# A change to a kernel

A Trainium2 kernel in Tile. Each change is traced through the code before it is run; then its result is given, and at the end why.

## The kernel

This version passes the check below. Parts that the changes do not touch are left out, as marked.

~~~python
from contextlib import ExitStack
import concourse.bass as bass
import concourse.tile as tile
from concourse import mybir
from concourse._compat import with_exitstack
F32 = mybir.dt.float32
I32 = mybir.dt.int32
AF = mybir.ActivationFunctionType
OP = mybir.AluOpType
AX = mybir.AxisListType
P = 128
D = 128
H = 2
C = D // H
MSG = 64
TD = 32
ED = TD + MSG
GT = 4
GE = GT * P
LOG_GE = 9
RW = MSG + 3
# ... lines 22 to 34 left out
T = 8
CE = T * P
NN = P // H
NC = 105
EW = ED + 1
MID = P // 2 - 1
BITS = 8
EC = ED + 2 * BITS
FW = 1 + D + EC
# ... lines 44 to 48 left out
def general(ctx: ExitStack, tc: tile.TileContext, x, src, dst, edge_attr_64, edge_weight, node_vec,
            time_w, time_b, conv1, conv2, bn_g, bn_b, out):
    nc = tc.nc
    N = x.shape[0]
    E = src.shape[0]
    NB = -(-N // P)
    NP = NB * P
    NF = N // P
    NR = N - NF * P
    EP = next(p for p in range(P, 0, -1) if E % p == 0)
    EC = E // EP
    G = E // GE + NB
    const = ctx.enter_context(tc.tile_pool(name="const", bufs=1))
    dram = ctx.enter_context(tc.tile_pool(name="dram", bufs=1, space=bass.MemoryType.DRAM))
# ... lines 63 to 72 left out
    ident = const.tile([P, P], F32, name="ident")
    nc.vector.tensor_scalar(ident, jp, 0.0, None, op0=OP.is_equal)
    before = const.tile([P, P], F32, name="before")
    nc.vector.tensor_scalar(before, jp, 0.0, None, op0=OP.is_gt)
    ones = const.tile([P, P], F32, name="ones")
    nc.vector.memset(ones, 1.0)
    row = const.tile([P, 1], F32, name="row")
    nc.gpsimd.iota(row, pattern=[[0, 1]], base=0, channel_multiplier=1, allow_small_or_imprecise_dtypes=True)
    row1 = const.tile([P, 1], F32, name="row1")
    nc.vector.tensor_scalar(row1, row, 1.0, None, op0=OP.add)
    def bcast(name, ap, n):
        t = const.tile([P, n], F32, name=name)
        nc.sync.dma_start(t, bass.AP(tensor=ap.tensor, offset=ap.offset, ap=[[0, P], [1, n]]))
# ... lines 86 to 92 left out
    dsti = op.tile([EP, EC], I32, name="dsti")
    nc.sync.dma_start(dsti, dst.rearrange("(p j) -> p j", j=EC))
    srci = op.tile([EP, EC], I32, name="srci")
    nc.sync.dma_start(srci, src.rearrange("(p j) -> p j", j=EC))
    ew = op.tile([EP, EC], F32, name="ew")
    nc.sync.dma_start(ew, edge_weight.rearrange("(p j) -> p j", j=EC))
# ... lines 99 to 109 left out
    for c, w in ((1, conv1), (2, conv2)):
# ... lines 111 to 114 left out
        for i, m in enumerate("kvs"):
            nc.sync.dma_start(wkvs[:, i, :], w["W" + m])
            b = w["b" + m]
            nc.sync.dma_start(bkvs[:, i, :], bass.AP(tensor=b.tensor, offset=b.offset, ap=[[0, P], [1, D]]))
# ... lines 119 to 124 left out
    tw = bcast("tw", time_w, TD)
    tb = bcast("tb", time_b, TD)
# ... lines 127 to 130 left out
    step = RW * GT * (-(-64 // GT))
    zeros = op.tile([P, step], F32, name="zeros")
    nc.gpsimd.memset(zeros, 0.0)
    for s in range(0, span, step):
        n = min(step, span - s)
        nc.scalar.dma_start(flat[:, s:s + n], zeros[:, :n])
    hi_i = op.tile([EP, EC], I32, name="hi_i")
    nc.vector.tensor_scalar(hi_i, dsti, 7, None, op0=OP.arith_shift_right)
    lo_i = op.tile([EP, EC], I32, name="lo_i")
    nc.vector.tensor_scalar(lo_i, dsti, P - 1, None, op0=OP.bitwise_and)
    hi = op.tile([EP, EC], F32, name="hi")
    nc.vector.tensor_copy(hi, hi_i)
    lo1 = op.tile([EP, EC], F32, name="lo1")
    nc.vector.tensor_scalar(lo1, lo_i, 1.0, None, op0=OP.add)
    srcf = op.tile([EP, EC], F32, name="srcf")
    nc.vector.tensor_copy(srcf, srci)
    with tc.tile_pool(name="ow", bufs=2) as ow, tc.tile_pool(name="ops", bufs=1, space=bass.MemoryType.PSUM) as ops:
        per = op.tile([EP, NB], F32, name="per")
        for b in range(NB):
            oh = ow.tile([EP, EC], F32, name="oh")
            nc.vector.tensor_scalar(oh, hi, float(b), None, op0=OP.is_equal, op1=OP.add, accum_out=per[:, b:b + 1])
# ... lines 152 to 156 left out
        nc.vector.tensor_scalar(ng_i, tot, float(GE - 1), None, op0=OP.add)
# ... lines 158 to 162 left out
        nc.vector.tensor_tensor_scan(sgi, ones[:, :NB], ng, 0.0, OP.mult, OP.add)
# ... lines 164 to 166 left out
        nc.vector.scalar_tensor_tensor(off, sg[:EP], float(GE), pre, op0=OP.mult, op1=OP.add)
# ... lines 168 to 171 left out
        for b in range(NB):
            nc.vector.scalar_tensor_tensor(blk, gi, sg[:, b:b + 1], blk, op0=OP.is_ge, op1=OP.add)
        rows = const.tile([P, G], I32, name="rows")
        nc.vector.tensor_scalar(rows, blk, float(P), row, op0=OP.mult, op1=OP.add)
        same = const.tile([P, G], F32, name="same")
# ... lines 177 to 180 left out
        posf = op.tile([EP, EC], F32, name="posf")
        nc.vector.memset(posf, -1.0)
        for b in range(NB):
            oh = ow.tile([EP, EC], F32, name="oh")
            nc.vector.tensor_scalar(oh, hi, float(b), None, op0=OP.is_equal)
            run = ow.tile([EP, EC], F32, name="run")
            nc.vector.tensor_tensor_scan(run, ones[:EP, 0:1].to_broadcast([EP, EC]), oh, off[:, b:b + 1],
                                         OP.mult, OP.add)
            hit = ow.tile([EP, EC], F32, name="hit")
            nc.vector.tensor_mul(hit, run, oh)
            nc.vector.tensor_add(posf, posf, hit)
        pos = op.tile([EP, EC], I32, name="pos")
        nc.vector.tensor_copy(pos, posf)
    skip = const.tile([P, NB, D], F32, name="skip")
    def project(c, b0, n, hT, kv_d, qt_d, work, psum):
        wq, bqs, wkvs, bkvs, _ = wt[c]
# ... lines 197 to 212 left out
    with tc.tile_pool(name="pw", bufs=2) as pw, tc.tile_pool(name="pps", bufs=2, space=bass.MemoryType.PSUM) as pps:
        for b0 in range(0, NB, 4):
            n = min(4, NB - b0)
            pt = pps.tile([P, GE], F32, name="pt")
            for i in range(n):
                nc.tensor.transpose(pt[:, i * P:(i + 1) * P], xall[:, b0 + i, :], ident)
            xt = pw.tile([P, GE], F32, name="xt")
            nc.scalar.copy(xt[:, :n * P], pt[:, :n * P])
            project(1, b0, n, xt[:, :n * P], kv1_d, qt1_d, pw, pps)
    ecols = max(j for j in range(1, 26) if EC % j == 0)
    ea3 = edge_attr_64.rearrange("(p j) d -> p j d", j=EC)
    with tc.tile_pool(name="rw", bufs=3) as rwp:
        for j0 in range(0, EC, ecols):
# ... lines 226 to 231 left out
            for j in range(ecols):
                s = nc.gpsimd.indirect_dma_start(
                    out=rec_d, out_offset=bass.IndirectOffsetOnAxis(ap=pos[:, j0 + j:j0 + j + 1], axis=0),
                    in_=r[:, j, :], in_offset=None)
                tc.declare_no_dep(s.ins, group="records", reason="each edge has a slot of its own")
                tc.add_to_no_dep_group("records", s.ins)
    order.close()
    srcs = const.tile([P, G, GT], I32, name="srcs")
    dloc = const.tile([P, G, GT], F32, name="dloc")
    def encode(r, kv, work):
        def t3(name):
            return work.tile([P, GT, TD], F32, name=name)
        shape = [P, GT, TD]
# ... lines 245 to 250 left out
        nc.vector.tensor_scalar(k, arg, INV_2PI, ROUND, op0=OP.mult, op1=OP.add)
        nc.vector.tensor_scalar(k, k, ROUND, None, op0=OP.subtract)
        for part in (PI_A, PI_B, PI_C):
            nc.vector.scalar_tensor_tensor(arg, k, -part, arg, op0=OP.mult, op1=OP.add)
# ... lines 255 to 258 left out
        for a in COS[-2:0:-1]:
            nc.vector.scalar_tensor_tensor(h, h, a, z, op0=OP.add, op1=OP.mult)
        nc.scalar.activation(r[:, :, :TD], h, AF.Copy, bias=COS[0])
    def conv(c, kv_d, qt_d, agg_d):
        we = wt[c][4]
        w = 2 * D + (c == 1)
        with ExitStack() as cs:
            load = cs.enter_context(tc.tile_pool(name=f"load{c}", bufs=3))
            work = cs.enter_context(tc.tile_pool(name=f"work{c}", bufs=3))
            state = cs.enter_context(tc.tile_pool(name=f"state{c}", bufs=2))
            p_tr = cs.enter_context(tc.tile_pool(name=f"p_tr{c}", bufs=3, space=bass.MemoryType.PSUM))
            p_s = cs.enter_context(tc.tile_pool(name=f"p_s{c}", bufs=2, space=bass.MemoryType.PSUM))
            p_pt = cs.enter_context(tc.tile_pool(name=f"p_pt{c}", bufs=2, space=bass.MemoryType.PSUM))
            p_av = cs.enter_context(tc.tile_pool(name=f"p_av{c}", bufs=1, space=bass.MemoryType.PSUM))
# ... lines 273 to 278 left out
            def front(g):
                rowsg = rows[:, g:g + 1]
                eat = load.tile([ED, GE], F32, name="eat")
                if c == 1:
                    r = load.tile([P, GT, TD + RW], F32, name="r")
                    nc.sync.dma_start(r[:, :, TD:], rec_d[g * GE:(g + 1) * GE, :].rearrange("(t p) d -> p t d", p=P))
                    nc.vector.tensor_copy(srcs[:, g, :], r[:, :, ED + 1])
# ... lines 286 to 288 left out
                qt = load.tile([P, P], F32, name="qt")
                nc.gpsimd.indirect_dma_start(out=qt, out_offset=None, in_=qt_d,
                                             in_offset=bass.IndirectOffsetOnAxis(ap=rowsg, axis=0))
                kv = load.tile([P, GT, w], F32, name="kv")
                for t in range(GT):
                    nc.gpsimd.indirect_dma_start(out=kv[:, t, :], out_offset=None, in_=kv_d,
                                                 in_offset=bass.IndirectOffsetOnAxis(ap=srcs[:, g, t:t + 1], axis=0))
                if c == 1:
                    encode(r, kv, work)
                    pe = p_tr.tile([P, GE], F32, name="pe", tag="tr")
                    for t in range(GT):
                        nc.tensor.transpose(pe[:ED, t * P:(t + 1) * P], r[:, t, :ED], ident)
# ... lines 301 to 309 left out
                for t in range(GT):
                    nc.tensor.transpose(pk[:, t * P:(t + 1) * P], kve[:, t, 0, :], ident)
# ... lines 312 to 314 left out
                for t in range(GT):
                    nc.tensor.transpose(pd[:, t * P:(t + 1) * P], dloc[:, g, t:t + 1].to_broadcast([P, P]), ident)
# ... lines 317 to 319 left out
            def back(g, qt, kve, kt, mask):
                nonlocal m, den, acc
                rowsg = rows[:, g:g + 1]
                s = work.tile([P, H, GE], F32, name="s")
                top = work.tile([P, H], F32, name="top")
                for h in range(H):
                    ps = p_s.tile([P, GE], F32, name="ps")
                    nc.tensor.matmul(ps, qt[h * C:(h + 1) * C, :], kt[h * C:(h + 1) * C, :], start=True, stop=True)
                    nc.vector.tensor_tensor_reduce(s[:, h, :], ps, mask, 1.0, MASKED, OP.add, OP.max,
                                                   top[:, h:h + 1])
                mp = work.tile([P, H], F32, name="mp")
                nc.vector.tensor_scalar(mp, m, same[:, g:g + 1], fresh[:, g:g + 1], op0=OP.mult, op1=OP.add)
# ... lines 332 to 337 left out
                keep = work.tile([P, H], F32, name="keep")
                nc.scalar.activation(keep, drop, AF.Exp)
                nc.vector.tensor_scalar(keep, keep, same[:, g:g + 1], None, op0=OP.mult)
                sums = work.tile([P, H], F32, name="sums")
                pv = p_av.tile([P, H, C], F32, name="pv")
                for h in range(H):
                    nc.scalar.activation(s[:, h, :], s[:, h, :], AF.Exp, bias=neg[:, h:h + 1],
                                         accum_out=sums[:, h:h + 1])
                    pp = p_pt.tile([P, GT, P], F32, name="pp")
                    for t in range(GT):
                        nc.tensor.transpose(pp[:, t, :], s[:, h, t * P:(t + 1) * P], ident)
                    pt = work.tile([P, GT, P], F32, name="pt")
                    nc.scalar.copy(pt, pp)
                    for t in range(GT):
                        nc.tensor.matmul(pv[:, h, :], pt[:, t, :], kve[:, t, 1, h * C:(h + 1) * C],
# ... lines 353 to 355 left out
                nc.vector.tensor_mul(den, old, keep)
# ... lines 357 to 359 left out
                nc.vector.tensor_mul(acc, old, keep[:, :, None].to_broadcast([P, H, C]))
# ... lines 361 to 367 left out
                nc.gpsimd.indirect_dma_start(out=agg_d, out_offset=bass.IndirectOffsetOnAxis(ap=rowsg, axis=0),
                                             in_=res, in_offset=None)
# ... lines 370 to 374 left out
    with ExitStack() as bs:
        one = bs.enter_context(tc.tile_pool(name="bn1", bufs=1))
        pw = bs.enter_context(tc.tile_pool(name="bnw", bufs=2))
        pps = bs.enter_context(tc.tile_pool(name="bnp", bufs=2, space=bass.MemoryType.PSUM))
        hT = one.tile([P, NP], F32, name="hT")
        for b0 in range(0, NB, 4):
# ... lines 381 to 384 left out
            pt = pps.tile([P, GE], F32, name="pt")
            for i in range(n):
                nc.tensor.transpose(pt[:, i * P:(i + 1) * P], a[:, i, :], ident)
            nc.scalar.copy(hT[:, b0 * P:(b0 + n) * P], pt[:, :n * P])
        mu = one.tile([P, 1], F32, name="mu")
        nc.vector.tensor_reduce(mu, hT[:, :N], AX.X, OP.add)
# ... lines 391 to 395 left out
        nc.vector.tensor_scalar(var, var, 1.0 / N, EPS, op0=OP.mult, op1=OP.add)
# ... lines 397 to 401 left out
        for b0 in range(0, NB, 4):
# ... lines 403 to 407 left out
    with tc.tile_pool(name="ln", bufs=2) as ln:
        nb = 7
        for b0 in range(0, NB, nb):
# ... lines 411 to 417 left out
            nc.vector.tensor_reduce(mean, y, AX.X, OP.add)
# ... lines 419 to 423 left out
            nc.vector.tensor_reduce(var, sq, AX.X, OP.add)
            nc.vector.tensor_scalar(var, var, 1.0 / D, EPS, op0=OP.mult, op1=OP.add)
# ... lines 426 to 435 left out
def load_features(nc, pl, mw, x, node_vec):
    N = x.shape[0]
    NF = N // P
    NR = N - NF * P
    xall = pl.xall = pl.hT[:, :NF * D].rearrange("p (b d) -> p b d", d=D)
    pl.cuts = list(zip(range(0, NF, 12), [*range(12, NF, 12), NF]))
    for b0, b1 in pl.cuts:
# ... lines 443 to 450 left out
def pass_features(nc, pl, mw, dram, N):
    NF = pl.xall.shape[1]
    pl.xv_d = dram.tile([N, 1 + D], F32, name="xv_d")
    rows = mw.tile([P, NF, 1 + D], F32, name="fxrows", bufs=1)
    nc.vector.tensor_copy(rows[:, :, 0], pl.times)
    to = pl.xv_d[:NF * P, :].rearrange("(p b) d -> p b d", b=NF)
    for i, (b0, b1) in enumerate(pl.cuts):
        (nc.scalar.copy if i % 2 else nc.vector.tensor_copy)(rows[:, b0:b1, 1:], pl.xall[:, b0:b1])
        nc.sync.dma_start(to[:, b0:b1], rows[:, b0:b1])
        yield
    if N > NF * P:
        nc.sync.dma_start(pl.xv_d[NF * P:N, :], pl.rest[:N - NF * P])
def room(nc, pl, const, c, w, brief=None):
    brief = brief or const
    wq, wk = (brief.tile([P, D], F32, name=f"{name}{c}") for name in ("fwq", "fwk"))
    web, ws = (const.tile([P, D], F32, name=f"{name}{c}") for name in ("fwe", "fws"))
    bq, bk = (const.tile([P, 1], F32, name=f"{name}{c}") for name in ("fbq", "fbk"))
    nc.gpsimd.memset(web[:32], 0.0)
    pl.raw[c] = (wq, wk, web, bq, bk)
    pl.web[c] = web
    pl.ws[c] = ws
    return ((wq, w["Wq"]), (wk, w["Wk"]), (web[P - EW:P - 1], w["We"]), (bq, w["bq"].rearrange("(p a) -> p a", a=1)),
            (bk, w["bk"].rearrange("(p a) -> p a", a=1)), (web[P - 1:], w["bv"].rearrange("(a d) -> a d", a=1)),
# ... lines 474 to 478 left out
def broadcast(nc, const, name, ap, n):
    t = const.tile([P, n], F32, name=name)
    nc.sync.dma_start(t, bass.AP(tensor=ap.tensor, offset=ap.offset, ap=[[0, P], [1, n]]))
    return t
def load_others(nc, pl, const, conv2, bn_g, bn_b):
    for i, (to, ap) in enumerate(pl.later):
        nc.sync.dma_start(to, ap)
        if i % 2:
            yield
    pl.bs2 = broadcast(nc, const, "fbs2", conv2["bs"], D)
    yield
    pl.bng = load_column(nc.sync, const, "fbng", bn_g)
    pl.bnb = load_column(nc.sync, const, "fbnb", bn_b)
    yield
def matrices(nc, pl, c, const, bank, brief=None):
    wq, wk, web, bq, bk = pl.raw[c]
    turned = []
    for i, w in enumerate((wq, wk, web)):
        pt = bank()
        nc.tensor.transpose(pt, w, pl.ident)
        t = (brief or const).tile([P, P], F32, name=f"ftr{c}{i}")
        if i < 2:
            nc.scalar.copy(t, pt)
        else:
            nc.vector.memset(t, 0.0)
            nc.vector.tensor_copy(t[:, :ED], pt[:, P - EW:P - 1])
            nc.vector.tensor_copy(t[:, ED:EW], bk)
        turned.append(t)
        yield
    wqt, wkt, wett = turned
    for i, kt in enumerate((wkt, wett)):
        for h in range(H):
# ... lines 511 to 519 left out
            pl.mats[c].append((a, b))
            yield
    if c == 0:
        pl.mats[c].append((pl.ws[0], pl.bs1))
def codes(nc, pl, const, mw, bank):
# ... lines 525 to 529 left out
    nc.vector.tensor_scalar(cn[:, ED + BITS:EC], bits, 0.0, APART, op0=OP.is_equal, op1=OP.mult)
    pt = bank()
    nc.tensor.transpose(pt, cn, pl.ident)
    pl.code = const.tile([P, P], F32, name="fcode")
    nc.vector.tensor_copy(pl.code, pt)
def tables(nc, pl, c, fT, b0, work, bank):
    o = work.tile([P, GE, H, 3 - c], F32, name="fo", tag="fo", bufs=1)
    for i, (a, b) in enumerate(pl.mats[c]):
# ... lines 538 to 543 left out
        else:
            nc.vector.scalar_tensor_tensor(
                o[:, :, i - H, 1].rearrange("p (b n) -> p b n", n=P), pg.rearrange("p (b n) -> p b n", n=P), b,
                pl.code[:, None, :].to_broadcast([P, GE // P, P]), op0=OP.add, op1=OP.add)
        if i == len(pl.mats[c]) - 1:
            nc.scalar.dma_start(pl.tab_d[c][:, b0 * GE:(b0 + 1) * GE], o)
        yield
def turn_features(nc, pl, mp, N):
    xT, xall = pl.xT, pl.xall
    NF = xall.shape[1]
    nc.vector.memset(xT[:, N:], 0.0)
    lanes = xT[:, :NF * P].rearrange("d (p b) -> d b p", b=NF)
    for b0 in range(0, NF, 4):
        n = min(4, NF - b0)
        px = mp.tile([P, 4, P], F32, name="fpx")
        for i in range(n):
            nc.tensor.transpose(px[:, i], xall[:, b0 + i], pl.ident)
        eng = nc.scalar.copy if b0 // 4 % 2 else nc.vector.tensor_copy
        eng(lanes[:, b0:b0 + n], px[:, :n])
    if N > NF * P:
        px = mp.tile([P, 4, P], F32, name="fpx")
        nc.tensor.transpose(px[:, 0], pl.rest[:, 1:], pl.ident)
        nc.vector.tensor_copy(xT[:, NF * P:N], px[:, 0, :N - NF * P])
@with_exitstack
def ordered(ctx: ExitStack, tc: tile.TileContext, pl, x, dst, edge_attr_64, conv2, bn_g, bn_b, out):
    nc = tc.nc
    N = x.shape[0]
    E = dst.shape[0]
    NP = pl.NP
    hT = pl.hT
    ident, wv, web, tw, tb = pl.ident, pl.wv, pl.web, pl.tw, pl.tb
    const = ctx.enter_context(tc.tile_pool(name="fconst", bufs=1))
    dram = ctx.enter_context(tc.tile_pool(name="fdram", bufs=1, space=bass.MemoryType.DRAM))
    h_d = dram.tile([N, D], F32, name="h_d")
    hn_d = dram.tile([N, D], F32, name="hn_d")
    at_round = [0]
    stats = const.tile([P, -(-N // GE), 6], F32, name="fstats")
    res_d = dram.tile([NP, D], F32, name="res_d")
    enc_d = dram.tile([NC, P, T * TD], F32, name="enc_d")
    et_d = dram.tile([NC, EC, CE], F32, name="et_d")
    xT = pl.xT = const.tile([P, NP], F32, name="fxT")
    def first(k):
        return max(0, N - NN * (NC - k)), min(N - 1 if k == NC - 1 else N - NN, NN * k)
    base = N - 2 * NN
    tail_d = dram.tile([3 * NN, D], F32, name="tail_d")
    qpi = const.tile([P, 1], F32, name="qpi")
# ... lines 590 to 596 stand in the diff
        work = cs.enter_context(tc.tile_pool(name=f"fwork{c}", bufs=2))
        small = cs.enter_context(tc.tile_pool(name=f"fsmall{c}", bufs=3))
        lnp = cs.enter_context(tc.tile_pool(name="fln", bufs=2)) if c else None
        p_tr = cs.enter_context(tc.tile_pool(name=f"fp_tr{c}", bufs=3, space=bass.MemoryType.PSUM))
        p_s = cs.enter_context(tc.tile_pool(name=f"fp_s{c}", bufs=3, space=bass.MemoryType.PSUM))
        p_a = cs.enter_context(tc.tile_pool(name=f"fp_a{c}", bufs=1, space=bass.MemoryType.PSUM))
        p_o = cs.enter_context(tc.tile_pool(name=f"fp_o{c}", bufs=1, space=bass.MemoryType.PSUM))
        pl.bank = lambda: p_tr.tile([P, GE], F32, name="fpg", tag="tr")
        together = mybir.DependencyInfo(mybir.DependencyClass.Sync, mybir.DependencyReason.DATA)
        ets = [pl.xT[:EC, i * CE:(i + 1) * CE] for i in range(AHEAD + 2)]
        ch = {}
        norm = [None, None, None]
        done = []
        def fetch(k):
            s = ch[k] = Plan()
# ... lines 612 to 617 stand in the diff
            if c:
                nc.vector.memset(f[:, :, D + EW:1 + D + EW], 1.0)
            else:
                bits = small.tile([P, T, BITS], I32, name="fbits")
                nc.vector.tensor_tensor(bits, pl.dsts[:, :, k:k + 1].to_broadcast([P, T, BITS]),
                                        pl.bitm[:, None, :].to_broadcast([P, T, BITS]), OP.bitwise_and)
                nc.vector.tensor_scalar(f[:, :, D + EW:D + EW + BITS], bits, 0.0, None, op0=OP.is_equal)
                nc.vector.tensor_copy(f[:, :, D + EW + BITS:], bits)
            s.tab = load.tile([P, NN * H, 3 - c], F32, name="ftab")
            nc.sync.dma_start(s.tab, pl.tab_d[c][:, bass.ds(s.nb, NN)].rearrange("p n h w -> p (n h) w"))
            if c:
                s.z = load.tile([P, T, TD], F32, name="fz", bufs=AHEAD)
                nc.sync.dma_start(s.z, enc_d[k].rearrange("p (t d) -> p t d", d=TD))
                s.et = ets[k % len(ets)]
# ... lines 632 to 644 stand in the diff
            s = ch[k]
            if not args:
                args.append(work.tile([P, 2, T, TD], F32, name="farg"))
            arg = args[0][:, len(args) - 1]
            args.append(k)
            rel = work.tile([P, T], F32, name="frel")
            turn = work.tile(shape, F32, name="fturns", bufs=1)
            nc.vector.tensor_sub(rel, s.f[:, :, 0], pl.ew[:, :, k])
            nc.vector.tensor_mul(arg, rel[:, :, None].to_broadcast(shape), tw[:, None, :].to_broadcast(shape))
            nc.vector.tensor_add(arg, arg, tb[:, None, :].to_broadcast(shape))
            nc.vector.tensor_scalar(turn, arg, INV_2PI, 0.25, op0=OP.mult, op1=OP.add)
            nc.vector.tensor_scalar(turn, turn, ROUND, ROUND, op0=OP.add, op1=OP.subtract)
            for part in (PI_A, PI_B, PI_C):
                nc.vector.scalar_tensor_tensor(arg, turn, -part, arg, op0=OP.mult, op1=OP.add)
            nc.vector.tensor_scalar(arg, arg, -3 * HALF_PI, HALF_PI, op0=OP.max, op1=OP.min)
        def sine():
            arg, *of = args
            args.clear()
            z = work.tile([P, 2, T, TD], F32, name="fzs")
            nc.scalar.activation(z[:, :len(of)], arg[:, :len(of)], AF.Sin, bias=qpi)
            turned.extend((k, z[:, i]) for i, k in enumerate(of))
        def settle(k):
            s = ch[k]
            nc.vector.tensor_copy(s.f[:, :, 1 + D + TD:D + EW], s.msg)
        def place():
            for k, z in turned:
                nc.vector.tensor_copy(ch[k].f[:, :, 1 + D:1 + D + TD], z)
                nc.sync.dma_start(enc_d[k].rearrange("p (t d) -> p t d", d=TD), z)
            turned.clear()
        def turn_in(k, u):
            s = ch[k]
            if u == 0:
# ... lines 677 to 688 stand in the diff
                nc.scalar.copy(s.ft[:, u * GE:(u + 1) * GE], px)
            if c:
# ... lines 691 to 697 stand in the diff
        def score(k, u):
            s = ch[k]
            if u == 0:
                s.ps = []
# ... lines 702 to 709 stand in the diff
            for u in range(2):
                nc.vector.tensor_reduce(low[:, u:u + 1], s.ps[u], AX.X, OP.min)
            s.bias = small.tile([P, 1], F32, name="fm")
            nc.vector.tensor_scalar(s.bias, low[:, 0:1], HIGHEST, low[:, 1:2], op0=OP.min, op1=OP.min)
        def weigh(k):
            s = ch[k]
            s.s = work.tile([P, CE], F32, name="fs")
            for u in range(2):
                nc.scalar.activation(s.s[:, u * GE:(u + 1) * GE], s.ps[u], AF.Exp, bias=s.bias, scale=-1.0)
        def turn_weights(k):
            s = ch[k]
            s.pt = work.tile([P, CE], F32, name="fpt")
            for u in range(2):
# ... lines 723 to 735 stand in the diff
            nc.vector.tensor_scalar(inv, s.pa[:, D + ED:], 1e-30, None, op0=OP.max)
            nc.vector.reciprocal(inv, inv)
            s.a = small.tile([P, D + EW], F32, name="fa")
            nc.vector.tensor_scalar(s.a, s.pa, inv, None, op0=OP.mult)
        def normalise(k):
            rows = ch[k].f[:, :, 1:1 + D]
            for i, op in enumerate((OP.mult, OP.add)):
                nc.vector.tensor_tensor(rows, rows, pl.spread[:, None, i].to_broadcast([P, T, D]), op)
            nc.vector.tensor_scalar(rows, rows, 0.0, None, op0=OP.max)
        def finish_turn(k):
            s = ch[k]
            s.po = p_o.tile([P, 2, P], F32, name="fpo")
            nc.tensor.transpose(s.po[:, 0], s.a[:, :D], ident)
            nc.tensor.transpose(s.po[:, 1], s.a[:, EW:], ident)
            s.at = small.tile([P, 2, P], F32, name="fat")
            nc.vector.tensor_copy(s.at, s.po)
        def apply(k):
            s = ch[k]
# ... lines 754 to 766 stand in the diff
            if c == 0:
                res = small.tile([P, NN], F32, name="fres")
                heads = po[:, 0].rearrange("p (n h) -> p n h", h=H)
                for h in range(H):
                    r = slice(h * C, (h + 1) * C)
                    nc.vector.tensor_add(res[r], heads[r, :, h], s.tab[r, ::H, 2])
                nc.sync.dma_start(hT[:, bass.ds(s.nb, NN)], res)
                return
            k0 = max(i for i in STARTS if i <= k)
            g = k - k0
            n = next(i for i in (*STARTS, NC) if i > k) - k0
            if g == 0:
                norm[:] = [lnp.tile([NN, LG, D], F32, name="fy"), lnp.tile([NN, LG], F32, name="fvar"), []]
            y, var, where = norm
            where.append(s.nb)
            res = small.tile([NN, D], F32, name="fres")
            mean = small.tile([NN, 1], F32, name="fmean")
            nc.vector.scalar_tensor_tensor(res, po[:NN, 0], 1.0, s.r, op0=OP.mult, op1=OP.add, accum_out=mean)
            nc.vector.tensor_scalar(mean, mean, -1.0 / D, None, op0=OP.mult)
            nc.vector.tensor_scalar(y[:, g], res, mean, None, op0=OP.add)
            sq = small.tile([NN, D], F32, name="fsq")
            nc.scalar.activation(sq, y[:, g], AF.Square, accum_out=var[:, g:g + 1])
            if g == n - 1:
                nc.vector.tensor_scalar(var[:, :n], var[:, :n], 1.0 / D, EPS, op0=OP.mult, op1=OP.add)
                nc.scalar.activation(var[:, :n], var[:, :n], AF.Sqrt)
                nc.vector.reciprocal(var[:, :n], var[:, :n])
                for i, at_ in enumerate(where):
                    done.append((k0 + i, at_, y[:, i], var[:, i:i + 1]))
        def store(j, at, rows, scale):
            o = small.tile([NN, D], F32, name="fout")
            nc.scalar.activation(o, rows, AF.Copy, scale=scale)
            if j < NC - 1:
                nc.sync.dma_start(out[bass.ds(at, NN), :], o)
            if j > NC - 3:
                nc.sync.dma_start(tail_d[bass.ds(at - base, NN), :], o)
        def pull(gen, n):
            for _ in range(n):
                next(gen, None)
        with cs, tc.manual_schedule():
            for k in range(-AHEAD, NC + 3):
                def on(j):
# ... lines 808 to 816 stand in the diff
                    turn_weights(k - 1)
                place()
                if on(k - 2):
                    divide(k - 2)
                if on(k):
                    score(k, 1)
                if on(k):
                    lowest(k)
                if on(k - 2):
                    finish_turn(k - 2)
                if on(k + 1):
                    turn_in(k + 1, 0)
                if on(k - 1):
                    gather_sums(k - 1)
                if on(k):
                    weigh(k)
                if on(k + 1):
                    turn_in(k + 1, 1)
                if on(k - 2):
                    apply(k - 2)
                if on(k + 2):
                    settle(k + 2)
                for j in (k + 2,) if k < SINGLE else (k + 2, k + 3) if k == SINGLE else (k + 3,):
                    if c == 0 and on(j):
# ... lines 841 to 846 stand in the diff
                if on(k - 2):
                    finish(k - 2)
                if len(args) == 3 or args and k == NC - 4:
                    sine()
                if c and on(k):
                    if k < RAW:
                        normalise(k)
                    nc.vector.tensor_copy(ch[k].f[:, :, 1 + D:1 + D + TD], ch[k].z)
                for _ in range(min(len(done), 2 if k > NC - 12 else 1)):
                    store(*done.pop(0))
            at_round[0] = 2 * NC
            for _ in extra:
                pass
            for rows in done:
                store(*rows)
    NT = NP // GE
    with tc.tile_pool(name="fpw", bufs=2) as pw:
        with tc.tile_pool(name="ftp", bufs=3, space=bass.MemoryType.PSUM) as mp, tc.manual_schedule():
            turn_features(nc, pl, mp, N)
        def pass_rows(b0):
            r0 = b0 * GE
            n = min(GE, N - r0)
            rows = turned_rows(b0)
            nc.vector.bn_stats(stats[:, b0], hT[:, r0:r0 + n])
            yield
            put_rows(h_d, b0, rows)
            yield
        def turned_rows(b0):
            r0 = b0 * GE
            n = -(-min(GE, N - r0) // P)
            pt = pl.bank().rearrange("p (b d) -> p b d", d=P)
            for i in range(n):
                nc.tensor.transpose(pt[:, i], hT[:, r0 + i * P:r0 + (i + 1) * P], ident)
            rows = pw.tile([P, GE // P, P], F32, name="fhr", tag="rows", bufs=3)
            nc.vector.tensor_copy(rows[:, :n], pt[:, :n])
            return rows
        def put_rows(to, b0, rows):
            r0 = b0 * GE
            n = min(GE, N - r0)
            full = n // P
            if full:
                nc.sync.dma_start(to[r0:r0 + full * P, :].rearrange("(b p) d -> p b d", p=P), rows[:, :full])
            left = n - full * P
            for a, b in ((0, left // 16 * 16), (left // 16 * 16, left)):
                if a < b:
                    nc.sync.dma_start(to[r0 + full * P + a:r0 + full * P + b, :], rows[a:b, full])
        def rest():
# ... lines 894 to 897 left out
            for b0 in range(1, NT):
                yield from tables(nc, pl, 0, xT[:, b0 * GE:(b0 + 1) * GE], b0, pw, lambda: pl.bank())
                for _ in range(2):
                    next(others, None)
                    yield
            yield from others
            for b0 in range(-(-N // GE)):
                while at_round[0] < 3 + max(k for k in range(NC) if first(k)[0] < (b0 + 1) * GE):
                    yield
                yield from pass_rows(b0)
        conv(0, rest())
        moments = const.tile([P, 2], F32, name="fmom")
        nc.vector.bn_aggr(moments, stats)
        std = const.tile([P, 1], F32, name="fstd")
        nc.vector.tensor_scalar(std, moments[:, 1:], EPS, None, op0=OP.add)
        nc.scalar.activation(std, std, AF.Sqrt)
        scale = pl.scale = const.tile([P, 1], F32, name="fscale")
        nc.vector.reciprocal(scale, std)
        nc.vector.tensor_mul(scale, scale, pl.bng)
        shift = pl.shift = const.tile([P, 1], F32, name="fshift")
        nc.vector.tensor_mul(shift, scale, moments[:, 0:1])
        nc.vector.tensor_sub(shift, pl.bnb, shift)
        def residual(b0):
            r0 = b0 * GE
            xr = pw.tile([P, 4, D], F32, name="fxr", tag="rows", bufs=3)
            n = min(GE, N - r0)
            full = n // P
            if full:
                nc.scalar.dma_start(xr[:, :full], x[r0:r0 + full * P, :].rearrange("(b p) d -> p b d", p=P))
            if full < 4:
                nc.vector.memset(xr[:, full:], 0.0)
                nc.scalar.dma_start(xr[:n - full * P, full], x[r0 + full * P:N, :])
            yield
            pg = pl.bank().rearrange("p (b d) -> p b d", d=D)
            for i in range(4):
                nc.tensor.matmul(pg[:, i], hT[:, r0 + i * P:r0 + (i + 1) * P], pl.ws[1], start=True, stop=True)
            nc.vector.tensor_add(xr, xr, pg)
            nc.vector.tensor_add(xr, xr, pl.bs2[:, None, :].to_broadcast([P, 4, D]))
            nc.scalar.dma_start(res_d[r0:r0 + GE, :].rearrange("(b p) d -> p b d", p=P), xr)
        def block(b0):
            res = residual(b0)
            next(res)
            yield from tables(nc, pl, 1, hT[:, b0 * GE:(b0 + 1) * GE], b0, pw, lambda: pl.bank())
            next(res, None)
            yield
# ... lines 943 to 952 stand in the diff
            relu(0)
            for _ in block(0):
                pass
            diag = const.tile([P, 2, P], F32, name="fdiag")
            spread = pl.spread = const.tile([P, 2, P], F32, name="fspread")
            pb = pp.tile([P, 2, P], F32, name="fpb", bufs=1)
            for i, col in enumerate((scale, shift)):
                nc.vector.tensor_scalar(diag[:, i], ident, col, None, op0=OP.mult)
                nc.tensor.matmul(pb[:, i], pl.ones, diag[:, i], start=True, stop=True)
            nc.vector.tensor_copy(spread, pb)
        def rest():
            for b0 in range(1, NT):
                yield from block(b0)
                yield
                yield
        conv(1, rest(), first_blocks)
    nc.sync.dma_start(out[N - NN:N, :], tail_d[NN:2 * NN, :])
@with_exitstack
def tile_gnn_resnorm(ctx: ExitStack, tc: tile.TileContext, x, src, dst, edge_attr_64, edge_weight, node_vec,
                     time_w, time_b, conv1, conv2, bn_g, bn_b, out):
    nc = tc.nc
    N = x.shape[0]
    E = src.shape[0]
    step = -(-E // NC)
    keep = ctx.enter_context(tc.tile_pool(name="keep", bufs=1))
    made = ctx.enter_context(tc.tile_pool(name="made", bufs=1, space=bass.MemoryType.DRAM))
    nbs = keep.tile([1, NC], I32, name="nbs")
    sls = keep.tile([1, NC], I32, name="sls")
    oki = keep.tile([1, 1], I32, name="oki")
    got = Plan()
    with tc.tile_pool(name="plan", bufs=1) as pl, tc.tile_pool(name="planw", bufs=2) as mw, \
            tc.tile_pool(name="planp", bufs=2, space=bass.MemoryType.PSUM) as pp, tc.manual_schedule():
        R = NC - 1
        win = pl.tile([R, P], I32, name="win")
        for r0, r1 in ((0, R // 16 * 16), (R // 16 * 16, R)):
            nc.sync.dma_start(win[r0:r1], bass.AP(tensor=dst.tensor, offset=dst.offset + step * (r0 + 1) - MID,
                                                  ap=[[step, r1 - r0], [1, P]]))
        NP = got.NP = -(-(N + NN) // GE) * GE
        got.hT = keep.tile([P, NP], F32, name="fhT")
        nc.gpsimd.memset(got.hT[:, N:], 0.0)
        got.rest = keep.tile([P, 1 + D], F32, name="fxrest")
        got.raw, got.web, got.ws, got.mats = {}, {}, {}, ([], [])
        got.tab_d = [made.tile([P, NP, H, 3 - c], F32, name=f"tab{c}_d") for c in (0, 1)]
        x0 = pl.tile([P, GE // P, D], F32, name="fx0")
        for i, (to, ap) in enumerate(room(nc, got, keep, 0, conv1, pl)):
            nc.scalar.dma_start(to, ap)
            if i == 1:
                nc.scalar.dma_start(x0, x[:GE, :].rearrange("(b p) d -> p b d", p=P))
        got.bs1 = load_column(nc.scalar, keep, "fbs1", conv1["bs"])
# ... lines 1002 to 1004 left out
        nc.sync.dma_start(alld[:, :ww], bass.AP(tensor=dst.tensor, offset=dst.offset, ap=[[ws_, P], [1, ww]]))
        load_features(nc, got, mw, x, node_vec)
        got.wv = [keep.tile([P, D], F32, name=f"fwv{c}") for c in (0, 1)]
        got.later = [*room(nc, got, keep, 1, conv2), (got.wv[1], conv2["Wv"])]
# ... lines 1009 to 1011 left out
        nc.gpsimd.iota(tau_i, pattern=[[0, 1]], base=step, channel_multiplier=step)
        lane_i = pl.tile([P, 1], I32, name="lane_i")
        nc.gpsimd.iota(lane_i, pattern=[[0, 1]], base=0, channel_multiplier=1)
        ident = got.ident = keep.tile([P, P], F32, name="fident")
        nc.vector.tensor_scalar(ident, jpp, 0.0, None, op0=OP.is_equal)
        nxt = pl.tile([P, NC], F32, name="nxt")
        nc.vector.tensor_scalar(nxt, jpp[:, :NC], 1.0, None, op0=OP.is_equal)
        ones = got.ones = keep.tile([P, P], F32, name="pones")
# ... lines 1020 to 1023 left out
        bitm = got.bitm = keep.tile([P, BITS], I32, name="fbitm")
# ... lines 1025 to 1032 left out
        for i, w in enumerate((slice(0, MID + 1), slice(MID, P))):
            nc.vector.tensor_scalar(eqw[:, w], winf[:, w], winf[:, MID:MID + 1], None, op0=OP.is_equal, op1=OP.add,
                                    accum_out=cnt[:, i:i + 1])
        edge = pl.tile([R, 2], F32, name="edge")
        nc.vector.tensor_scalar(edge[:, 0:1], cnt[:, 0:1], -1.0, 1.0, op0=OP.mult, op1=OP.add)
        nc.vector.tensor_copy(edge[:, 1:], cnt[:, 1:])
        nc.vector.tensor_tensor(edge, edge, tau_i[:R].to_broadcast([R, 2]), OP.add)
# ... lines 1040 to 1043 left out
        both = pp.tile([P, 3, NC], F32, name="both", tag="fpx")
# ... lines 1045 to 1051 left out
        for i, (since, n) in enumerate(((up, NN), (down_, NN - 1))):
            nc.vector.scalar_tensor_tensor(reach[:, i, 1:], since[:, :NC - 1], float(CE), up[:, 1:], op0=OP.add,
                                           op1=OP.is_ge)
            nc.vector.scalar_tensor_tensor(near[:, i, 1:], node[:, :NC - 1], float(n), node[:, 1:], op0=OP.add,
# ... lines 1056 to 1059 left out
        nc.vector.tensor_tensor_scan(later, reach[:, 0], reach[:, 1], 0.0, OP.mult, OP.add)
# ... lines 1061 to 1063 left out
        NR = -(-NC // 16) * 16
        slots = pl.tile([1, NR], F32, name="slots")
        nc.vector.memset(slots, 0.0)
        nc.vector.tensor_scalar(slots[:, :NC], ends[:, 1, :NC], float(E - CE), None, op0=OP.min)
        pi = pp.tile([P, 1], F32, name="pi", tag="one", bufs=1)
        at = pl.tile([P, 1], I32, name="at")
        nc.tensor.matmul(pi[:NR], slots, ones[0:1, 0:1], start=True, stop=True)
        nc.vector.tensor_copy(at[:NR], pi[:NR])
        flats = []
        for flat, dtype in ((src, I32), (dst, I32), (edge_weight, F32)):
            t = pl.tile([NR, T, P], dtype, name=f"rows{len(flats)}")
            nc.gpsimd.indirect_dma_start(
                out=t.rearrange("c t p -> c (t p)"), out_offset=None, in_=flat.rearrange("(e a) -> e a", a=1),
                in_offset=bass.IndirectOffsetOnAxis(ap=at[:NR], axis=0))
            flats.append(t)
# ... lines 1079 to 1081 left out
        def bank():
            return pp.tile([P, P], F32, name="fpt")
        def wide():
            return pp.tile([P, GE], F32, name="fpx")
        span = pl.tile([1, 2, NC], F32, name="span")
        nc.vector.tensor_sub(span, ends[:, :, 1:], ends[:, :, :NC])
        nc.vector.tensor_scalar(span[:, 0], span[:, 0], float(NN), None, op0=OP.is_gt)
        nc.vector.tensor_scalar(span[:, 1], span[:, 1], float(CE), None, op0=OP.is_gt)
        bad = pl.tile([1, 4], F32, name="bad")
        nc.vector.tensor_scalar(bad[:, 3:], ends[:, 0, NC - 2:NC - 1], N - NN + 0.5, None, op0=OP.is_gt)
        nc.vector.tensor_reduce(bad[:, 0:1], span, AX.XY, OP.add)
# ... lines 1093 to 1095 left out
        nc.vector.tensor_reduce(bad[:, 2:3], two, AX.X, OP.add)
        passed = pass_features(nc, got, mw, made, N)
        next(passed)
        srcs = got.srcs = keep.tile([P, T, NC], I32, name="fsrcs")
        ew = got.ew = keep.tile([P, T, NC], F32, name="few")
        dsts = got.dsts = keep.tile([P, T, NC], I32, name="fdsts")
        def columns(t, to):
            if t.dtype != F32:
                f = mw.tile([NC, T, P], F32, name="rowf")
                nc.vector.tensor_copy(f, t[:NC])
                t = f
            t = t.rearrange("c t p -> c (t p)").rearrange("c (p t) -> c t p", t=T)
            for t0 in range(0, T, 4):
                pt = pp.tile([P, 4, NC], F32, name="fpx")
                for i in range(4):
                    nc.tensor.transpose(pt[:, i], t[:NC, t0 + i], ident[:NC, :NC])
                nc.vector.tensor_copy(to[:, t0:t0 + 4], pt)
        for _ in matrices(nc, got, 0, keep, bank, pl):
            pass
        codes(nc, got, keep, mw, bank)
        pt = wide()
        for i in range(GE // P):
            nc.tensor.transpose(pt[:, i * P:(i + 1) * P], x0[:, i], ident)
        xT0 = pl.tile([P, GE], F32, name="fxT0")
        nc.vector.tensor_copy(xT0, pt)
# ... lines 1121 to 1123 left out
        nc.vector.tensor_reduce(worst, down, AX.X, OP.add)
# ... lines 1125 to 1136 left out
        for _ in first_table:
            pass
        columns(flats[0], srcs)
        for _ in passed:
            pass
        got.tw = broadcast(nc, keep, "ftw", time_w, TD)
        got.tb = broadcast(nc, keep, "ftb", time_b, TD)
        nc.sync.dma_start(got.wv[0], conv1["Wv"])
        pb = pp.tile([1, 1], F32, name="pb", tag="one", bufs=1)
# ... lines 1146 to 1148 left out
        nc.vector.tensor_reduce(tot, bad, AX.X, OP.add)
# ... lines 1150 to 1180 left out
~~~

## The check

Each version is built for the chip and then run in the instruction-level simulator with its race detector on. The run must end, and the outputs must be finite and agree with the reference within bounds. A version can fail by a data race, a semaphore race, a deadlock, NaN or inf, wrong values, a read of memory that it has not written, or a refusal by the build. The simulator fills memory that was never written with NaN and refuses most reads of bytes that still belong to an earlier tile. Tile gives a tile its slot at its first write; tiles of one tag take their slots in the order in which the code first writes them, while other ready work may be reordered; a deadlock over slots is found when the kernel is built.

## Change 1, to the kernel above

~~~diff
--- before.py
+++ after.py
@@ -590,7 +590,8 @@
     nc.vector.memset(qpi, HALF_PI)
     AHEAD = 4
     SINGLE = 40
-    RAW = 3
+    RAW = 6
+    WIDEN = range(SINGLE - 4, SINGLE)
     def conv(c, extra, first_blocks=None):
         cs = ExitStack()
         load = cs.enter_context(tc.tile_pool(name=f"fload{c}", bufs=AHEAD + 2))
@@ -612,6 +613,7 @@
             lo, hi = first(k)
             s.nb = nc.sync.value_load(pl.nbs[0:1, k:k + 1], min_val=lo, max_val=hi)
             sl = nc.sync.value_load(pl.sls[0:1, k:k + 1], min_val=0, max_val=E - CE)
+            s.rows = []
             s.f = f = load.tile([P, T, FW], F32, name="ff")
             s.msg = load.tile([P, T, MSG], F32, name="fmsg", bufs=3)
             nc.sync.dma_start(s.msg, edge_attr_64[bass.ds(sl, CE), :].rearrange("(p t) d -> p t d", t=T))
@@ -632,13 +634,20 @@
                 nc.sync.dma_start(s.et, et_d[k])
                 s.r = load.tile([NN, D], F32, name="fr", bufs=AHEAD + 3)
                 nc.sync.dma_start(s.r, res_d[bass.ds(s.nb, NN), :])
-        def gather(k):
-            f = ch[k].f
-            ch[k].rows = [
-                nc.gpsimd.indirect_dma_start(
-                    out=f[:, t, (1 if c else 0):1 + D], out_offset=None, in_=(h_d if k < RAW else hn_d) if c else pl.xv_d,
-                    in_offset=bass.IndirectOffsetOnAxis(ap=pl.srcs[:, t, k:k + 1], axis=0))
-                for t in range(T)]
+        queue = [(k, t) for k in range(NC) for t in range(T)]
+        allowed = [-1, False]
+        def gather(step):
+            k, t = queue.pop(0)
+            row = nc.gpsimd.indirect_dma_start(
+                out=ch[k].f[:, t, (1 if c else 0):1 + D], out_offset=None,
+                in_=(h_d if k < RAW else hn_d) if c else pl.xv_d,
+                in_offset=bass.IndirectOffsetOnAxis(ap=pl.srcs[:, t, k:k + 1], axis=0))
+            if step is not None:
+                tc.add_manual_dep(row.ins, step.ins.name, together, reason="gathers keep to the pace of the chunks")
+            ch[k].rows.append(row)
+        def tick(step, extra=False):
+            if queue and queue[0][0] <= allowed[0] and (allowed[1] or not extra):
+                gather(step)
         shape = [P, T, TD]
         args, turned = [], []
         def encode(k):
@@ -677,12 +686,14 @@
                 s.ft = work.tile([P, CE], F32, name="fft")
                 if c == 0:
                     s.et = work.tile([EC, CE], F32, name="fet")
+            assert u or len(s.rows) == T
             px = p_tr.tile([P, GE], F32, name="fpx", tag="tr")
             for t in range(4):
                 turn = nc.tensor.transpose(px[:, t * P:(t + 1) * P], s.f[:, u * 4 + t, 1:1 + D], ident)
                 for row in s.rows:
                     tc.add_manual_dep(turn.ins, row.ins.name, together, reason="all rows of a chunk are awaited at once")
                 s.rows = []
+            tick(turn, u == 1)
             if c and k < RAW:
                 nc.scalar.activation(s.ft[:, u * GE:(u + 1) * GE], px, AF.Relu, bias=pl.shift, scale=pl.scale)
             else:
@@ -691,7 +702,8 @@
                 return
             pe = p_tr.tile([P, GE], F32, name="fpe", tag="tr")
             for t in range(4):
-                nc.tensor.transpose(pe[:EC, t * P:(t + 1) * P], s.f[:, u * 4 + t, 1 + D:], ident)
+                turn = nc.tensor.transpose(pe[:EC, t * P:(t + 1) * P], s.f[:, u * 4 + t, 1 + D:], ident)
+            tick(turn, True)
             nc.scalar.copy(s.et[:, u * GE:(u + 1) * GE], pe[:EC])
             if u:
                 nc.sync.dma_start(et_d[k], s.et)
@@ -702,8 +714,8 @@
             ps = p_s.tile([P, GE], F32, name="fps")
             s.ps.append(ps)
             w = slice(u * GE, (u + 1) * GE)
-            nc.tensor.matmul(ps, s.tab[:, :, 0], s.ft[:, w], start=True, stop=False)
-            nc.tensor.matmul(ps, s.tab[:EC, :, 1], s.et[:, w], start=False, stop=True)
+            tick(nc.tensor.matmul(ps, s.tab[:, :, 0], s.ft[:, w], start=True, stop=False))
+            tick(nc.tensor.matmul(ps, s.tab[:EC, :, 1], s.et[:, w], start=False, stop=True), True)
         def lowest(k):
             s = ch[k]
             low = small.tile([P, 2], F32, name="flow")
@@ -723,13 +735,17 @@
                 pp = p_tr.tile([P, GE], F32, name="fppt", tag="tr")
                 for t in range(4):
                     at = u * GE + t * P
-                    nc.tensor.transpose(pp[:, t * P:(t + 1) * P], s.s[:, at:at + P], ident)
+                    turn = nc.tensor.transpose(pp[:, t * P:(t + 1) * P], s.s[:, at:at + P], ident)
+                tick(turn, u == 1)
                 nc.scalar.copy(s.pt[:, u * GE:(u + 1) * GE], pp)
         def gather_sums(k):
             s = ch[k]
             s.pa = p_a.tile([P, D + EW], F32, name="fpa")
             for t in range(T):
-                nc.tensor.matmul(s.pa, s.pt[:, t * P:(t + 1) * P], s.f[:, t, 1:1 + D + EW], start=t == 0, stop=t == T - 1)
+                add = nc.tensor.matmul(s.pa, s.pt[:, t * P:(t + 1) * P], s.f[:, t, 1:1 + D + EW], start=t == 0,
+                                       stop=t == T - 1)
+                if t in (1, 4, 7):
+                    tick(add)
         def divide(k):
             s = ch[k]
             inv = small.tile([P, 1], F32, name="finv")
@@ -754,13 +770,14 @@
             po, at = s.po, s.at
             if c == 0:
                 nc.tensor.matmul(po[:, 0], wv[c], at[:, 0], start=True, stop=False)
-                nc.tensor.matmul(po[:, 0], web[c], at[:, 1], start=False, stop=True)
+                tick(nc.tensor.matmul(po[:, 0], web[c], at[:, 1], start=False, stop=True))
                 return
             at = at.rearrange("p i (n h) -> p i n h", h=H)
             for h in range(H):
                 r = slice(h * C, (h + 1) * C)
                 nc.tensor.matmul(po[:NN, 0, r], at[:, 0, :, h], wv[c][:, r], start=True, stop=False)
-                nc.tensor.matmul(po[:NN, 0, r], at[:, 1, :, h], web[c][:, r], start=False, stop=True)
+                last = nc.tensor.matmul(po[:NN, 0, r], at[:, 1, :, h], web[c][:, r], start=False, stop=True)
+            tick(last)
         def finish(k):
             s = ch.pop(k)
             po = s.po
@@ -808,9 +825,11 @@
                     return 0 <= j < NC
                 if on(k + AHEAD):
                     fetch(k + AHEAD)
-                    gather(k + AHEAD)
-                if k == -AHEAD and c:
-                    first_blocks()
+                if k == -3:
+                    for _ in range(T + T // 2 if c else 2 * T):
+                        gather(None)
+                wider = c == 0 and k >= WIDEN[0]
+                allowed[:] = k + (4 if wider else 3), k < 4 or wider and k in WIDEN
                 if on(k):
                     score(k, 0)
                 if on(k - 1):
@@ -841,6 +860,8 @@
                         encode(j)
                         if j < SINGLE + 3:
                             sine()
+                if c and k in range(3):
+                    first_blocks(k)
                 if k >= 0:
                     at_round[0] = k
                     pull(extra, 2 if k < 4 or k > 96 else 1)
@@ -943,10 +964,10 @@
         def relu(b0):
             r = slice(b0 * GE, (b0 + 1) * GE)
             nc.scalar.activation(hT[:, r], hT[:, r], AF.Relu, bias=shift, scale=scale)
-        def first_blocks():
-            for b0 in range(1, NT):
+        def first_blocks(k):
+            for b0 in range(4 * k + 1, 4 * k + 5):
                 relu(b0)
-            for b0 in range(-(-N // GE)):
+            for b0 in range(4 * k + (k > 0), 4 * k + 5):
                 put_rows(hn_d, b0, turned_rows(b0))
         with tc.tile_pool(name="fpp2", bufs=3, space=bass.MemoryType.PSUM) as pp, tc.manual_schedule():
             pl.bank = lambda: pp.tile([P, GE], F32, name="fpg")
~~~

### Trace

1. Hunks in order.
- `RAW` goes 3 to 6; `WIDEN` is 36..39.
- `fetch` sets `s.rows = []`.
- `gather` becomes one indirect DMA per call, taken from `queue` of (k, t). Outside the prefill a manual dependency ties it to a PE instruction, and `tick` limits it by `allowed`.
- `turn_in` asserts 8 rows and ticks after its transposes.
- `score`, `turn_weights`, `gather_sums` and `apply` tick on PE results.
- In the loop, `gather(k + AHEAD)` is replaced by a prefill at k == -3 of 12 (c=1) or 16 (c=0) rows, and `allowed` is set each trip.
- `first_blocks` moves from k == -4 into trips 0, 1, 2, ahead of `pull`, split into blocks 0..4, 5..8, 9..12. It touches `hT`, `hn_d`, PSUM tag "tr" and SBUF tag "rows".

2. Does the first prefill touch a chunk not yet fetched? `fetch(k + AHEAD)` runs at k=-4 for chunk 0 and at k=-3 for chunk 1, before `gather(None)`. The 16 rows are chunks 0 and 1; the 12 rows are chunk 0 and half of 1. Later `allowed[0]` is k+3, whose fetch was at k-1, or k+4, whose fetch is earlier in the same trip. `ch[k]` always exists.

3. Run c=0 for the assert `u or len(s.rows) == T`. Start with 16.
- k=-1: `turn_in(0)` needs 8. It gives 4 ticks (extras count since k<4), total 20, chunk limit 2.
- k=0: `score` gives 4 and `turn_in(1)` (needs 16) gives 4, total 28.
- k=1: `turn_in(2)` needs 24; 28 are already there. The trip has 13 ticks, capped by `allowed` 4 at 40.
- k=2 caps at 48, k=3 at 56.
- k=4: plain ticks are score 2, turn_weights 1, turn_in 1, gather_sums 3, apply 1, which is 8, total 64.
After that the count is 8(k+4) against a need of 8(k+2).

4. Does `encode`, which reads `s.f[:, :, 0]` in c=0, run before its rows are emitted? `encode(k+2)` stands after `apply`, so the trip's ticks are over. k=-2: chunk 0, present. k=-1: chunk 1, present. k=0: chunk 2 needs 24 and has 28. k=1: chunk 3 needs 32 and has 40. At k=35 the total is 312. k=36 has 14 ticks, total 326, below the cap 328. k=37 reaches cap 336, k=38 344, k=39 352. k=40 encodes 42 and 43, needing 352, and has 360. k=101 encodes 104, needing all 840; the pace 8(k+5) has covered that. The count suffices.

5. Run c=1, where `turn_in` returns before `pe`. Start with 12.
- k=-1: chunk 0 is complete; two ticks, 14.
- k=0: `score(0,0)` and `score(0,1)` bring 18 before `turn_in(1,0)`, which needs 16; end 20.
- k=1: score 2, turn_weights 2, score 2 make 26 before `turn_in(2,0)`, which needs 24; end 31.
- k=2: 37 against 32, end 43.
- k=3: 49 against 40, end 55.
- k=4: plain ticks are again 1+2+1+3+1 = 8, end 63.
In general the end is 8k+31, so k=102 has drained the queue, and chunk 104 is turned at k=103. The tightest margin is 2 rows, at k=0 and k=1, and the assert holds.

6. Can a chunk that reads `hn_d` be gathered before `hn_d` is written? Chunks 6 and up read it. At k=2 `allowed[0]` is 5. Chunk 6 (index 48) first opens at k=3, while `first_blocks(2)` is emitted in trip k=2. The writes precede the reads in the program, and the DRAM tile gives the RAW edge. Chunks 3..5 now read raw `h_d`; both `turn_in` (`c and k < RAW`) and `normalise` (`k < RAW`) use the same constant. `normalise(k)` comes at the end of trip k, after `turn_in(k)` in trip k-1 and before `gather_sums(k)` in trip k+1. Values agree.

7. Do the block ranges cover everything? Relu runs 0 (before the conv), 1..4, 5..8, 9..12; puts run 0..4, 5..8, 9..12. That is right for 13 blocks, N in 6145..6656. N is not printed. `ets` slices 6*1024 = 6144 columns of `xT`, so NP is at least 6144; 12 blocks would also satisfy that. If N were at most 6144, `n` in `put_rows` would be zero or negative. This stays a residual risk. The fixed 3 x 4 + 1 split can only be meant for 13.

8. Does `rest()` read `hT` before its relu? `first_blocks(k)` precedes `pull(extra, ...)` in the trip. Block 1 starts in trip 0 with relu 1..4 done. A block takes about seven pulls at two per trip or fewer, so block 5 comes long after trip 1. The pull counts are unchanged, so the `tab_d` timing against `fetch` is too.

9. Tag "rows", bufs=3: trip 0 pulls `next(res)` for block 1, whose `xr` is written by DMA and held until about the fifth pull, in trip 2. Meanwhile `first_blocks(1)` and `(2)` create eight "rows" tiles. That nesting is new. Could they wait on `xr`? Slots come from a free pool; each `fhr` is written by a copy, read by its `put_rows` DMAs and then releasable, so two slots carry the eight tiles while `xr` keeps the third. Only a strict rotation would demand the slot of `xr`, whose last use comes later in the program, and that would be a deadlock. Taking any free slot closes it.

10. PSUM in `turned_rows`: `pl.bank()` is `p_tr`, tag "tr", evacuated by the copy directly after its transposes. Banks remain 3+3+1+1 = 8. `tables` evacuates its bank within each pulled piece, so nothing is held across `first_blocks`.

11. Can the new edges form a cycle? Each gather issued by `tick` waits for a PE instruction already emitted, and `turn_in` waits for rows already emitted, so every edge points backward in program order. The `ff` slot is taken at fetch by DVE writes; with 6 slots, `fetch(k+4)` reuses chunk k-2, last read by `gather_sums(k-2)` in trip k-1. The wait needs that instruction from the previous trip's `fetch`-side view: it runs at trip k-1, before trip k's fetch. The order holds.

12. Semaphores: the Trainium skill's DMA page says only the full completion increment proves landing. The rows are still awaited through Sync dependencies on the first transpose, and `f` accesses carry their tracked edges besides, so the u=1 transposes and `encode` are ordered too. The gathers write disjoint `t` columns, apart from the DVE-filled tail. Engine operands are unchanged.

13. Weighing: row counts, `hn_d` order and values all close. The riskiest new access is chunk 6's read of `hn_d`, closed by `allowed[:] = k + (4 if wider else 3)`, with `wider` false for c=1. Leftover doubts are the "rows" slot nesting (deadlock) and the unprinted N. The forecast is that the version passes.

Verdict before the run: it passes the check (chance of passing: 80 in 100).

### Result

The version deadlocked.

~~~text
DeadlockException: Deadlock detected!
Tile fhr_16596 (needed by I-16597, InstTensorCopy from kernel.py::902) is waiting for a slot of tag 'rows' of pool 'fpw' (bufs=3); all of that tag's slots are held by fhr_16572, fhr_16580, fhr_16588.
Tile fpg_16613 (needed by I-16614, InstMatmult from kernel.py::539) is waiting for a slot of tag 'tr' of pool 'fp_tr1' (bufs=3); all of that tag's slots are held by fpg_16591, fpg_16599, fpg_16610.
Tile fz_16512 (needed by I-16513, InstDMACopy from kernel.py::632) is waiting for a slot of tag 'fz' (without tag= or offset=, a tile's tag is its name) of pool 'fload1' (bufs=4); all of that tag's slots are held by fz_16339, fz_16368, fz_16433, fz_16463.
If the tiles on a line above must be live at the same time, raise bufs= for their tag or give some of them another tag.
  line 1200, in kernel: nc, given = launch_program(inputs)
  line 1193, in launch_program: with tile.TileContext(nc) as tc:
~~~

## Trying a fix

The copy at line 902 lacks a "rows" slot for fhr_16596; three earlier fhr hold all three. fz_16512, bufs=4, waits too. In conv(1), trip 0, `fetch(4)` queues the fz load on sync; it needs chunk 0's slot, whose reader, the copy from `ch[k].z`, stands at the trip's end. The moved `first_blocks(0)` precedes that copy: its puts queue on sync behind the load, and its fourth DVE copy waits for a put. DVE therefore never reaches the z copy, closing the cycle; the fpg line is a consequence. Trips 1 and 2 repeat the slip. One cure is to let the z copy precede `first_blocks(k)`. Moving `first_blocks` down instead would let `pull` read `hT` before its relu, so the `normalise` and z block moves up.

~~~diff
--- before.py
+++ after.py
@@ -861,4 +861,8 @@
                         if j < SINGLE + 3:
                             sine()
+                if c and on(k):
+                    if k < RAW:
+                        normalise(k)
+                    nc.vector.tensor_copy(ch[k].f[:, :, 1 + D:1 + D + TD], ch[k].z)
                 if c and k in range(3):
                     first_blocks(k)
@@ -870,8 +874,4 @@
                 if len(args) == 3 or args and k == NC - 4:
                     sine()
-                if c and on(k):
-                    if k < RAW:
-                        normalise(k)
-                    nc.vector.tensor_copy(ch[k].f[:, :, 1 + D:1 + D + TD], ch[k].z)
                 for _ in range(min(len(done), 2 if k > NC - 12 else 1)):
                     store(*done.pop(0))
~~~

The z copy now frees chunk k's fz slot before any fhr copy of that trip, so the sync queue can advance to the puts. `normalise(k)` still follows `turn_in(k)` and precedes `gather_sums(k)`. No tile or byte is added. The remaining risks are xr holding one "rows" slot during trips 1 and 2, which leaves two for the fhr tiles, and a race that the build failure hid. Passing is likely. Chance of passing: 86 in 100.

The patched version passed the check.

The run confirms that the new order builds and passes the check; the patched version was not run on a chip. The patch cures the fault and keeps every part of the change. What it gives up is that, in `conv(1, ...)`, the `z` copy now stands before `pull` on every trip with a chunk, and `normalise(k)` in trips 0 to 5, although `first_blocks` runs only in trips 0 to 2.

## Why change 1 failed

Under `tc.manual_schedule()` a slot wait in a queue holds up everything behind it, so the read that frees the slot must not wait for that later work. That each engine keeps the written order under `tc.manual_schedule()` is inferred from the message and fits the passing run. The earlier kernel called `first_blocks()` at k == -AHEAD, with only chunk 0 fetched, so no `fz` wait stood ahead of its puts.

On a chip. The build stops while the instructions are being ordered, so no program exists and nothing reaches a chip.

The trace in hindsight. Step 9 looked at the right tag and closed it wrongly: "each `fhr` is written by a copy, read by its `put_rows` DMAs and then releasable". It assumed those DMAs could run, without asking what stood ahead of them on `nc.sync`. It also examined `first_blocks(1)` and `(2)`, but not the five tiles of trip 0, where the stop occurs before any `xr` slot matters.

Step 11 claimed that every edge points backward. Its examples were the gather dependencies and `ff` with 6 slots; it never visited `fz` with 4, whose load in trip k waits for the `z` copy later in the same trip, which is a forward edge. The printed `bufs=AHEAD`, the `nc.sync.dma_start` in `put_rows` and the place of the `z` copy below the new call sufficed to find the ring. The `xr` nesting that step 9 feared caused no deadlock in the patched version. Step 7's range of N is too wide for the relu: above 6592 `NP` becomes 7168, and block 13, which holds only padding, would lose the relu that `range(1, NT)` gave it. That has no part in this stop.

To carry over. When a block of work moves into a pipelined loop, list every slot wait already pending on the queues it uses, and check that the release of each does not stand, on another engine, behind a part of the moved work that waits for something queued after that slot wait. Count the live tiles of every tag written by the prefetch, not only the largest.
